# A change to a kernel

A Trainium2 kernel in raw Bass. Each change is traced through the code before it is run; then its result is given, and at the end why.

## The inputs

The reference program's inputs, by name, type and shape:

~~~text
dense_ctx: float32 [1024, 16]
ids: int32 [1024, 32]
tbl_0: float32 [1250, 64]
tbl_1: float32 [12500, 64]
tbl_2: float32 [12500, 64]
tbl_3: float32 [1250, 64]
tbl_4: float32 [125000, 64]
tbl_5: float32 [1250, 64]
tbl_6: float32 [1000, 64]
tbl_7: float32 [12500, 64]
tbl_8: float32 [12500, 64]
tbl_9: float32 [1250, 64]
tbl_10: float32 [12500, 64]
tbl_11: float32 [1250, 64]
tbl_12: float32 [125000, 64]
tbl_13: float32 [125000, 64]
tbl_14: float32 [1000, 64]
tbl_15: float32 [1000, 64]
tbl_16: float32 [12500, 64]
tbl_17: float32 [1000, 64]
tbl_18: float32 [12500, 64]
tbl_19: float32 [1000, 64]
tbl_20: float32 [12500, 64]
tbl_21: float32 [1000, 64]
tbl_22: float32 [1250, 64]
tbl_23: float32 [1000, 64]
tbl_24: float32 [1250, 64]
tbl_25: float32 [1250, 64]
tbl_26: float32 [1000, 64]
tbl_27: float32 [1000, 64]
tbl_28: float32 [1250, 64]
tbl_29: float32 [1000, 64]
tbl_30: float32 [1000, 64]
tbl_31: float32 [1000, 64]
W_top1: float32 [512, 512]
b_top1: float32 [512]
W_top2: float32 [512, 256]
b_top2: float32 [256]
W_top3: float32 [256, 1]
L0_rec_kernel: float32 [64, 496, 64]
~~~

## The kernel

This version passes the check below.

~~~python
import numpy as np
import concourse.bass as bass
from concourse import mybir
from contextlib import ExitStack
BATCH, FIELDS, EMBED, DENSE = 1024, 32, 64, 16
PAIRS = FIELDS * (FIELDS - 1) // 2
HID1, HID2 = 512, 256
P = 128
TILES = FIELDS // 2
SIZE = 256
BLOCKS = BATCH // SIZE
SUBS = SIZE // P
K_ORDER = []
for tile in range(TILES):
    K_ORDER += [((tile, s), (tile, s + 1)) for s in range(0, tile - 1, 2)]
    if tile % 4 == 3:
        K_ORDER.append(((tile - 2, tile - 3), (tile, tile - 1)))
    if tile % 8 == 7:
        K_ORDER.append((tile, None))
NK = len(K_ORDER)
IN_PASSES = [((tile, 0), (tile, 1)) for tile in range(2, TILES)]
DOUBLES = [double for double in K_ORDER if double not in IN_PASSES]
ND = len(DOUBLES)
QUADS = ND // 2
SLOTS = 16
ZGROUPS, ZROWS = 2, 4
NP = len(IN_PASSES) // 2 * SUBS
SUMS = 16
assert NK == 62 and ND == 48 and QUADS == 24 and NP == 14 and len(IN_PASSES) * 8 + DENSE == P
def k_of(d):
    return K_ORDER.index(DOUBLES[d])
def self_tile(tile, bank, half, side):
    return tile - 7 + 4 * side + 2 * bank + half
def z_row(d, bank, half, side):
    q, first = divmod(d, 2)
    column_tile = 32 * (2 * first + bank)
    return (side, column_tile + 2 * q + half) if q < SLOTS else (2, column_tile + 16 * side + 2 * (q - SLOTS) + half)
def pass_row(tile, bank, field):
    return 8 * (tile - 2) + 4 * bank + field
def tile_of(d):
    return DOUBLES[d][0] if DOUBLES[d][1] is None else DOUBLES[d][1][0]
def pass_of(j):
    return 2 + 2 * (j // SUBS), j % SUBS
URING, PRING, CRING, RING, LANES = 3, 8, 3, 8, 8
BURST = 4
def quads_behind(n):
    return range(max(0, n // 2 - 3), n // 2 - 1) if n % BURST == BURST - 1 else range(0)
LOOKED_UP = BLOCKS * TILES
SMALL, CHUNKS = 1000, 8
PART = SMALL // CHUNKS
BY_VECTOR = 6
BY_SCALAR = CHUNKS - BY_VECTOR
SPLIT = ((0, 112), (112, PART))
FIELD_AT = list(range(FIELDS))
for here, there in ((4, 14), (5, 15), (7, 17), (8, 19), (9, 21)):
    FIELD_AT[here], FIELD_AT[there] = there, here
FRONT = (2, 3, 0, 1, 4)
BY_PRODUCT = tuple(m for m, tile in enumerate(FRONT) if tile >= 2)
PRODUCTS, FIRST_SMALL = len(BY_PRODUCT), 4
def tile_at(m):
    b, tile = divmod(m, TILES)
    return b, FRONT[tile] if b == 0 and tile < len(FRONT) else tile
IN_Z_PS = BY_PRODUCT[1:]
def copied_first(m):
    return max([n + 1 for n in range(m) if (n in IN_Z_PS) == (m in IN_Z_PS)], default=0) if m < len(FRONT) else m
def rows_needed(b, tile):
    return b * TILES + max(FRONT.index(t) if b == 0 and t in FRONT else t for t in range(tile + 1)) + 1
def lane_count(m):
    return 32 * SUBS * (m // LANES + (m % LANES not in BY_PRODUCT))
AHEAD = 30
SPACED = 12
def pieces_in_front(m):
    return max(0, (4 * m - AHEAD) * (ND + NP) // (4 * TILES))
K_FIRST = [min(d for d, double in enumerate(K_ORDER) if (double[1] or double)[0] == tile) for tile in range(2, TILES)] + [NK]
K_AFTER_TILE = [max(0, tile - 3) for tile in range(2, TILES)]
START, GATHER, LANDING = 3.2, 1.25, 2.35
PIECE, QUAD, TURN, TRANSPOSE, COPY, FOLD, FILL, PRODUCT, COMPARE = 0.87, 0.87, 0.17, 0.33, 0.55, 0.5, 0.23, 3.5, 3.8
class Plan:
    def __init__(self):
        self.order, self.before, self.behind, self.quads, self.sums, self.folded = [], [], [], [], [], []
        self.fill = [0] * LOOKED_UP
        self.now, self.copied, self.issued, self.there, self.done, self.here = 5.6, 0, START, [], [], []
        self.open, self.passes, self.summed, self.folds, self.doubles, self.through, self.marks = [], 0, [], 0, 0, [0], [(0, 0, 0)]
        while self.doubles < BLOCKS * ND:
            self.step()
        while self.open:
            self.add_sums(SUMS, 0)
    def landed(self, m):
        while len(self.there) <= m:
            n = len(self.there)
            if n in BY_PRODUCT:
                self.there.append(6.0 + COMPARE * (tile_at(n)[1] - 1) - PRODUCT)
                continue
            self.issued = max(self.issued, self.done[n - RING] if n >= RING else 0, self.through[pieces_in_front(n)]) + 2 * SUBS * GATHER
            self.there.append(self.issued - GATHER + LANDING)
        return self.there[m]
    def count(self):
        m = len(self.done)
        return 2 if m >= TILES and m % 2 == 0 else 1
    def next_there(self):
        return self.landed(len(self.done) + self.count() - 1)
    def left(self):
        n = self.doubles
        while n < BLOCKS * ND and rows_needed(n // ND, tile_of(n % ND)) <= len(self.done):
            n += 1
        return n - self.doubles
    def pass_there(self):
        b, j = divmod(self.passes, NP)
        return b < BLOCKS and len(self.open) < CRING and rows_needed(b, pass_of(j)[0] + 1) <= len(self.done)
    def transpose(self, into):
        m, count = len(self.done), self.count()
        if self.next_there() > self.now:
            if m < len(FRONT) and m not in BY_PRODUCT:
                self.fill[m] = int(0.8 * (self.next_there() - self.now) / FILL)
            self.now = self.next_there()
        into.append((m, count))
        if m in BY_PRODUCT:
            self.now = max(self.now + PRODUCT, 6.0 + COMPARE * (tile_at(m)[1] - 1))
        else:
            self.now += TURN + TRANSPOSE * count
        self.done += [self.now] * count
        self.copied = self.now + COPY
    def step(self):
        left, more = self.left(), len(self.done) < LOOKED_UP
        if more and (left == 0 or left == 1 and len(self.done) < TILES):
            if self.next_there() > self.now and self.pass_there():
                self.add_pass()
                return
            self.transpose(self.here)
            if left == 0:
                if self.left() and self.pass_there():
                    self.add_pass()
                if len(self.done) < TILES or not self.left():
                    return
        self.add_double()
    def append(self, what):
        self.order.append(what)
        self.before.append(self.here)
        self.here = []
        self.behind.append([])
        self.quads.append(range(0))
        self.sums.append([])
        self.folded.append(None)
        self.now += PIECE
        self.through.append(self.now + PIECE)
        self.mark()
        self.add_sums(6 if len(self.open) == CRING or self.doubles >= (BLOCKS - 1) * ND else 4, 2)
    def mark(self, quads=0):
        self.marks.append((self.now, len(self.order), quads or self.marks[-1][2]))
    def in_front(self, m, part):
        first, last = (next(mark[0] for mark in self.marks if mark[1] == n * (ND + NP)) for n in (1, BLOCKS))
        due = first + (last - first) / (4 * (LOOKED_UP - TILES)) * (4 * (m - TILES) - AHEAD + part)
        return max(mark for mark in self.marks if mark[0] <= max(0, due))
    def add_double(self):
        n = self.doubles
        b, d = divmod(n, ND)
        if self.left() and rows_needed(b, tile_of(d)) == len(self.done):
            self.now = max(self.now, self.copied)
        self.append((b, d, None))
        self.doubles += 1
        if n % BURST == BURST - 1:
            if self.pass_there():
                self.add_pass()
            if self.pass_there() and len(self.open) < 2:
                self.add_pass()
            if len(self.done) < LOOKED_UP and self.next_there() <= self.now - 1.5:
                self.transpose(self.behind[-1])
            self.quads[-1] = quads_behind(n)
            self.now += TURN
            for quad in self.quads[-1]:
                self.now += QUAD
                self.mark(quad + 1)
            self.now += TURN
            if self.summed and len(self.order) > self.summed[0] + 3:
                self.summed.pop(0)
                self.folded[-1] = self.folds
                self.folds += 1
                self.now += FOLD
    def add_pass(self):
        b, j = divmod(self.passes, NP)
        self.append((b, None, j))
        self.open.append([len(self.order) - 1, b, j, 0])
        self.passes += 1
    def add_sums(self, count, distance):
        while count > 0 and self.open and self.open[0][0] <= len(self.order) - 1 - distance:
            n, b, j, first = self.open[0]
            end = min(SUMS, first + count)
            count -= end - first
            self.sums[-1].append((b, j, first, end))
            self.open[0][3] = end
            if end == SUMS:
                self.open.pop(0)
                if j == NP - 1:
                    self.summed.append(len(self.order))
PLAN = Plan()
AT = {what: n for n, what in enumerate(PLAN.order)}
PIECES = len(PLAN.order)
SELFS = [(b, d) for b, d, _ in PLAN.order if d is not None and DOUBLES[d][1] is None]
assert PIECES == len(AT) == BLOCKS * (ND + NP) and PLAN.folds == BLOCKS
def tower(nc, ids, first_ids, tables, kern, dense, w1, b1, w2, b2, w3, out):
    f32, f32r, u32 = mybir.dt.float32, mybir.dt.float32r, mybir.dt.uint32
    ALU, ACT = mybir.AluOpType, mybir.ActivationFunctionType
    with ExitStack() as ctx:
        def sb(name, shape, dt=f32):
            return ctx.enter_context(nc.sbuf_tensor(name, shape, dt))
        def pb(name, shape):
            return ctx.enter_context(nc.psum_tensor(name, shape, f32))
        def sem(name):
            return ctx.enter_context(nc.semaphore(name))
        k_sb = sb("k_sb", [P, NK, 2, P])
        rows = sb("rows", [P, TILES, BATCH])
        nat = sb("nat", [P, RING, SUBS, P])
        nat01 = sb("nat01", [P, 2, SUBS, 2, P])
        prod = sb("prod", [P, PRING, 2, 2, SIZE])
        with nc.sbuf_tensor("id_row", [1, 2 * SIZE * PRODUCTS], f32r) as id_row, nc.sbuf_tensor("one_row", [1, PART], f32r) as one_row:
            pass
        pass_prod = sb("pass_prod", [P, CRING, 2, 2, SIZE])
        z_nat = sb("z_nat", [P, 2, SUBS, P])
        zT = sb("zT", [P, ZROWS, BATCH])
        by_self = sb("by_self", [P, 2, 2, SIZE])
        w3_sb = sb("w3_sb", [P, HID2 // P])
        b1_sb = sb("b1_sb", [P, HID1 // P])
        b2_sb = sb("b2_sb", [P, HID2 // P])
        y_sb = sb("y_sb", [P, BATCH // 4])
        ids_sb = sb("ids_sb", [P, BATCH // P * FIELDS], u32)
        ident = sb("ident", [P, P])
        row_number = sb("row_number", [P, CHUNKS])
        sel = sb("sel", [P, 62])
        zeros = sb("zeros", [P, P])
        w1_sb, w2_sb = rows[:, :, 0:P], rows[:, 0:HID1 * HID2 // P // P, P:2 * P]
        def cols_of(b):
            return slice(b * SIZE, (b + 1) * SIZE)
        k_flat = k_sb.rearrange("p d s n -> p (d s n)")
        small = [rows[0:PART, n, 2 * SIZE:] for n in range(4)]
        ones = [rows[0:PART, 4 + n, 2 * SIZE:] for n in range(12)] + [zT[0:PART, n, 2 * SIZE:] for n in range(4)]
        for t in range(2, PRODUCTS):
            spare = k_flat[0:PART, (NK - 20 * (t - 1)) * 2 * P:(NK - 20 * (t - 2)) * 2 * P].rearrange("p (x n) -> p x n", n=2 * SIZE)
            small += [spare[:, CHUNKS + h] for h in range(2)]
            ones += [spare[:, c] for c in range(CHUNKS)]
        small = [table.rearrange("p (c n) -> p c n", c=CHUNKS) for table in small]
        one_line = prod.rearrange("p r b s n -> p (r b s n)")[0:1]
        small_ids = one_line[:, 0:2 * SIZE * PRODUCTS].bitcast(u32)
        id_numbers = prod.rearrange("p r b s n -> p (r b s n)")[0:PART, 20 * SIZE:20 * SIZE + 2 * SIZE * PRODUCTS].rearrange("p (t n) -> p t n", t=PRODUCTS)
        one_line = one_line[:, 8 * SIZE:8 * SIZE + PART]
        def h1T(g, cols):
            return k_flat[:, g * BATCH + cols.start:g * BATCH + cols.stop]
        def h2T(g, cols):
            return k_flat[:, (4 + g) * BATCH + cols.start:(4 + g) * BATCH + cols.stop]
        u_ps = pb("u_ps", [P, URING, 2, 2, SIZE])
        t_ps = pb("t_ps", [P, 2, SUBS, P])
        z_ps = pb("z_ps", [P, 2, SIZE])
        id_ps = [u_ps[0:PART, URING - 1, n].rearrange("p h n -> p (h n)") for n in range(2)]
        u_flat = u_ps.rearrange("p r h s n -> p (r h) (s n)")
        def h_ps(n):
            return u_flat[:, n % 6, :]
        zeros_there = sem("zeros_there")
        ids_in, ident_zero, ident_ready = sem("ids_in"), sem("ident_zero"), sem("ident_ready")
        row_number_ready, ones_ready = sem("row_number_ready"), sem("ones_ready")
        distance_ready, ones_by_act = sem("distance_ready"), sem("ones_by_act")
        small_ids_in, small_table_in = sem("small_ids_in"), [sem(f"small_table_in{t}") for t in range(PRODUCTS)]
        one_line_ready, one_row_ready, ids_copied, id_row_ready, ids_spread = sem("one_line_ready"), sem("one_row_ready"), sem("ids_copied"), sem("id_row_ready"), sem("ids_spread")
        sel_zero, sel_ready = sem("sel_zero"), sem("sel_ready")
        gathered = [sem(f"gathered{s}") for s in range(LANES)]
        transposed, rows_ready, by_self_in = sem("transposed"), sem("rows_ready"), sem("by_self_in")
        k_in = [sem(f"k_in{n}") for n in range(TILES)]
        u_ready, prod_ready, summed, z_out = sem("u_ready"), sem("prod_ready"), sem("summed"), sem("z_out")
        z_zero, pass_summed, z_transposed, zT_out = sem("z_zero"), sem("pass_summed"), sem("z_transposed"), sem("zT_out")
        dense_in = [sem(f"dense_in{b}") for b in range(BLOCKS)]
        w1_in, w2_in, small_in = sem("w1_in"), sem("w2_in"), sem("small_in")
        h1_ps_ready, h1_ready, h2_ps_ready, h2_ready = sem("h1_ps_ready"), sem("h1_ready"), sem("h2_ps_ready"), sem("h2_ready")
        y_ps_ready, y_ready, stored = sem("y_ps_ready"), sem("y_ready"), sem("stored")
        def nat_of(m, s):
            b, tile = tile_at(m)
            return nat01[:, b % 2, s, tile, :] if tile < 2 else nat[:, m % RING, s, :]
        block_done = [max(AT[b, ND - 1, None], AT[b, None, NP - 1]) + 1 for b in range(BLOCKS)]
        block = ctx.enter_context(nc.Block())
        @block.gpsimd
        def _(pool):
            nc.gpsimd.memset(ident[:], 0.0).then_inc(ident_zero, 1)
            pool.wait_ge(ident_zero, 1)
            nc.gpsimd.affine_select(out=ident[:], in_=ident[:], compare_op=ALU.not_equal, fill=1.0, base=0,
                                    pattern=[[-1, P]], channel_multiplier=1).then_inc(ident_ready, 1)
            nc.gpsimd.iota(row_number[:], [[1, CHUNKS]], base=0, channel_multiplier=CHUNKS,
                           allow_small_or_imprecise_dtypes=True).then_inc(row_number_ready, 1)
            pool.wait_ge(ids_in, 16)
            for m in range(LOOKED_UP):
                if m in BY_PRODUCT:
                    continue
                b, tile = tile_at(m)
                if m >= LANES:
                    pool.wait_ge(transposed, m - LANES + 1)
                if tile == 0 and b >= 2:
                    pool.wait_ge(prod_ready, AT[b - 2, None, NP - 1] + 1)
                for n in range(SUBS):
                    for h in range(2):
                        if m < SPACED:
                            _, pieces, quads = PLAN.in_front(m, 2 * n + h)
                            if pieces:
                                pool.wait_ge(u_ready, pieces)
                            if quads:
                                pool.wait_ge(summed, quads)
                        else:
                            nc.gpsimd.memset(zeros[:], 0.0).then_inc(zeros_there, 1)
                            pool.wait_ge(zeros_there, 4 * (m - SPACED) + 2 * n + h + 1)
                        f = 2 * tile + h
                        col = (b * SUBS + n) * FIELDS + f
                        pool.indirect_dma_start(
                            nat_of(m, n)[:, h * EMBED:(h + 1) * EMBED], None, tables[f],
                            bass.IndirectOffsetOnAxis(ids_sb[:, col:col + 1], 0)).then_inc(gathered[m % LANES], 16)
            for m in range(LOOKED_UP - LANES, LOOKED_UP):
                pool.wait_ge(gathered[m % LANES], lane_count(m))
        @block.sync
        def _(sp):
            sp.dma_start(ids_sb[:], ids).then_inc(ids_in, 16)
            sp.dma_start(small_ids, first_ids).then_inc(small_ids_in, 16)
            def small_load(t):
                for h in range(2):
                    table = tables[FIRST_SMALL + 2 * t + h].rearrange("(p c) n -> p c n", c=CHUNKS)
                    for first, end in SPLIT:
                        sp.dma_start(small[2 * t + h][first:end], table[first:end]).then_inc(small_table_in[t], 16)
            for t in range(PRODUCTS):
                small_load(t)
            def by_self_load(n):
                b, d = SELFS[n]
                tile = DOUBLES[d][0]
                sp.wait_ge(rows_ready, b * TILES + tile + 1)
                if n > 0:
                    sp.wait_ge(prod_ready, AT[SELFS[n - 1] + (None,)] + 1)
                for bank in range(2):
                    for half in range(2):
                        t = self_tile(tile, bank, half, 0)
                        sp.dma_start(by_self[EMBED * half:EMBED * (half + 1), :, bank, :],
                                     rows[EMBED * (1 - bank):EMBED * (2 - bank), t:t + 5:4, cols_of(b)]).then_inc(by_self_in, 16)
            def dense_load(b):
                sp.dma_start(z_nat[:, b % 2, :, P - DENSE:P], dense[:, b * SUBS:(b + 1) * SUBS, :]).then_inc(dense_in[b], 16)
            for n, (first, end) in enumerate(zip(K_FIRST, K_FIRST[1:])):
                if K_AFTER_TILE[n] == 8:
                    by_self_load(0)
                if n == 0:
                    sp.wait_ge(gathered[FRONT.index(0)], lane_count(FRONT.index(0)))
                if K_AFTER_TILE[n]:
                    sp.wait_ge(transposed, K_AFTER_TILE[n])
                sp.dma_start(k_sb[:, first:end], kern[:, first:end]).then_inc(k_in[n + 2], 16)
            sp.dma_start(w3_sb[:], w3).then_inc(small_in, 16)
            sp.dma_start(b1_sb[:], b1).then_inc(small_in, 16)
            sp.dma_start(b2_sb[:], b2).then_inc(small_in, 16)
            sp.wait_ge(z_zero, 1)
            dense_load(0)
            dense_load(1)
            by_self_load(1)
            sp.wait_ge(prod_ready, block_done[0])
            sp.dma_start(w1_sb, w1).then_inc(w1_in, 16)
            sp.dma_start(w2_sb, w2).then_inc(w2_in, 16)
            for b in range(1, BLOCKS):
                by_self_load(2 * b)
                if b + 1 < BLOCKS:
                    sp.wait_ge(z_transposed, b)
                    dense_load(b + 1)
                by_self_load(2 * b + 1)
            sp.wait_ge(y_ready, 1)
            sp.dma_start(out.rearrange("o (k n) -> (o k) n", k=4), y_sb[0:P:32, :]).then_inc(stored, 16)
            sp.wait_ge(stored, 16)
        @block.scalar
        def _(act):
            def rows_out(m, count):
                b, tile = tile_at(m)
                act.wait_ge(transposed, m + count)
                if m in IN_Z_PS:
                    nc.scalar.activation(rows[:, tile, cols_of(b)], z_ps[:, 0], ACT.Copy).then_inc(rows_ready, 1)
                else:
                    nc.scalar.activation(rows[:, tile:tile + count, cols_of(b)],
                                         t_ps[:, 0:count].rearrange("p t n c -> p t (n c)"), ACT.Copy).then_inc(rows_ready, count)
            def add_along(b, j, first, end):
                tile, s = pass_of(j)
                if first == 0:
                    act.wait_ge(prod_ready, AT[b, None, j] + 1)
                for x in range(first, end):
                    bank, t, field = x // 8, x // 4 % 2, x % 4
                    row = pass_row(tile + t, bank, field)
                    of = pass_prod[:, (b * NP + j) % CRING, bank, t, field * EMBED:(field + 1) * EMBED]
                    op = nc.scalar.activation(of, of, ACT.Copy, accum_out=z_nat[:, b % 2, s, row:row + 1])
                if end == SUMS:
                    op.then_inc(pass_summed, 1)
            def z_evacuate(b, g):
                act.wait_ge(summed, b * QUADS + min(QUADS, (g + 1) * SLOTS))
                if g == 0:
                    nc.scalar.activation(zT[:, 0:2, cols_of(b)], z_ps[:], ACT.Copy).then_inc(z_out, 1)
                else:
                    nc.scalar.activation(zT[:, 2, cols_of(b)], z_ps[:, 0, :], ACT.Copy).then_inc(z_out, 1)
            def zT_evacuate(b):
                act.wait_ge(z_transposed, b + 1)
                nc.scalar.activation(zT[:, ZROWS - 1, cols_of(b)], t_ps[:, 0].rearrange("p n c -> p (n c)"), ACT.Copy).then_inc(zT_out, 1)
            act.wait_ge(ident_ready, 1)
            nc.scalar.activation(y_sb[:, 0:1], ident[:, 0:1], ACT.Copy)
            for t in range(PRODUCTS):
                act.wait_ge(ids_spread, t + 1)
                nc.scalar.activation(id_numbers[:, t], id_ps[t % 2], ACT.Copy).then_inc(ids_copied, 1)
            def make_ones(t):
                for c in range(BY_VECTOR, CHUNKS):
                    nc.scalar.activation(ones[t * CHUNKS + c], id_numbers[:, t], ACT.Abs, scale=-1.0, bias=row_number[0:PART, c:c + 1]).then_inc(distance_ready, 1)
                for c in range(BY_VECTOR, CHUNKS):
                    act.wait_ge(distance_ready, t * BY_SCALAR + c - BY_VECTOR + 1)
                    nc.scalar.activation(ones[t * CHUNKS + c], ones[t * CHUNKS + c], ACT.Relu, scale=-1.0, bias=1.0).then_inc(ones_by_act, 1)
            act.wait_ge(row_number_ready, 1)
            act.wait_ge(ids_copied, PRODUCTS)
            for t in range(2):
                make_ones(t)
            for n, (b, d, j) in enumerate(PLAN.order):
                for m, count in PLAN.before[n]:
                    if m == len(FRONT):
                        act.wait_ge(z_zero, 1)
                    rows_out(m, count)
                    if m in BY_PRODUCT[:-2]:
                        make_ones(BY_PRODUCT.index(m) + 2)
                for which in PLAN.sums[n]:
                    add_along(*which)
                for m, count in PLAN.behind[n]:
                    rows_out(m, count)
                for q in PLAN.quads[n]:
                    if q % QUADS in (SLOTS - 1, QUADS - 1):
                        z_evacuate(q // QUADS, q % QUADS // SLOTS)
                if PLAN.folded[n] is not None:
                    zT_evacuate(PLAN.folded[n])
            z_evacuate(BLOCKS - 1, ZGROUPS - 1)
            act.wait_ge(small_in, 48)
            def h1_out(n):
                m, cols = n % 4, slice(n // 4 * 512, (n // 4 + 1) * 512)
                act.wait_ge(h1_ps_ready, n + 1)
                nc.scalar.activation(h1T(m, cols), h_ps(n), ACT.Relu, bias=b1_sb[:, m:m + 1]).then_inc(h1_ready, 1)
            for n in range(8):
                h1_out(n)
            for n in range(4):
                m, cols = n % 2, slice(n // 2 * 512, (n // 2 + 1) * 512)
                act.wait_ge(h2_ps_ready, n + 1)
                nc.scalar.activation(h2T(m, cols), h_ps(8 + n), ACT.Relu, bias=b2_sb[:, m:m + 1]).then_inc(h2_ready, 1)
            act.wait_ge(y_ps_ready, 1)
            nc.scalar.activation(y_sb[0:97, :], h_ps(12)[0:97, 0:(BATCH // 4)], ACT.Copy).then_inc(y_ready, 1)
        @block.vector
        def _(dve):
            nc.vector.memset(one_line, 1.0).then_inc(one_line_ready, 1)
            nc.vector.memset(sel[:], 0.0).then_inc(sel_zero, 1)
            nc.vector.memset(z_nat[:], 0.0).then_inc(z_zero, 1)
            dve.wait_ge(one_line_ready, 1)
            nc.vector.tensor_copy(one_row[:], one_line).then_inc(one_row_ready, 1)
            dve.wait_ge(sel_zero, 1)
            nc.vector.memset(sel[0:EMBED, 30:31], 1.0).then_inc(sel_ready, 1)
            nc.vector.memset(sel[EMBED:P, 31:32], 1.0).then_inc(sel_ready, 1)
            dve.wait_ge(small_ids_in, 16)
            for t in range(PRODUCTS):
                part = slice(2 * SIZE * t, 2 * SIZE * (t + 1))
                nc.vector.tensor_copy(id_row[:, part], small_ids[:, part]).then_inc(id_row_ready, 1)
            dve.wait_ge(row_number_ready, 1)
            for n in range(PRODUCTS * CHUNKS):
                t, c = divmod(n, CHUNKS)
                if c >= BY_VECTOR:
                    continue
                dve.wait_ge(ids_copied, t + 1)
                for h in range(2):
                    half = slice(SIZE * h, SIZE * (h + 1))
                    nc.vector.tensor_scalar(ones[n][:, half], id_numbers[:, t, half], row_number[0:PART, c:c + 1], None, ALU.is_equal).then_inc(ones_ready, 1)
            def multiply_double(n, b, d):
                u, a = u_ps[:, n % URING], b * ND + d
                to = prod[:, a % PRING]
                dve.wait_ge(u_ready, n + 1)
                if a >= PRING:
                    dve.wait_ge(summed, (a - PRING) // 2 + 1)
                one, two = DOUBLES[d]
                if two is not None:
                    by = rows[:, one[1]:two[1] + 1:two[1] - one[1], cols_of(b)]
                    nc.vector.tensor_tensor(to, u, by.unsqueeze(1).to_broadcast([P, 2, 2, SIZE]), ALU.mult).then_inc(prod_ready, 1)
                else:
                    dve.wait_ge(by_self_in, 64 * (SELFS.index((b, d)) + 1))
                    nc.vector.tensor_tensor(to, u, by_self.rearrange("p s b n -> p b s n"), ALU.mult).then_inc(prod_ready, 1)
            def multiply_pass(n, b, j):
                u, k = u_ps[:, n % URING], b * NP + j
                dve.wait_ge(u_ready, n + 1)
                if k >= CRING:
                    dve.wait_ge(pass_summed, k - CRING + 1)
                by = nat01[:, b % 2, pass_of(j)[1]].rearrange("p t n -> p (t n)").unsqueeze(1).unsqueeze(1)
                nc.vector.tensor_tensor(pass_prod[:, k % CRING], u, by.to_broadcast([P, 2, 2, SIZE]), ALU.mult).then_inc(prod_ready, 1)
            for n, (b, d, j) in enumerate(PLAN.order):
                if d is not None:
                    multiply_double(n, b, d)
                else:
                    multiply_pass(n, b, j)
        @block.tensor
        def _(pe):
            def fill(n, count):
                if count and n >= URING:
                    pe.wait_ge(prod_ready, n - URING + 1)
                for _ in range(count):
                    nc.tensor.matmul(u_ps[:, n % URING, 0, 0, 0:P], ident[:], ident[:], start=True, stop=True)
            def transpose(m, count, folds):
                for t in range(m, m + count):
                    pe.wait_ge(gathered[t % LANES], lane_count(t))
                pe.wait_ge(rows_ready, copied_first(m))
                if folds:
                    pe.wait_ge(zT_out, folds)
                for t in range(count):
                    for s in range(SUBS):
                        op = nc.tensor.transpose(t_ps[:, t, s, :], nat_of(m + t, s), ident[:])
                op.then_inc(transposed, count)
            def spread_ids(t):
                pe.wait_ge(id_row_ready, t + 1)
                if t >= 2:
                    pe.wait_ge(ids_copied, t - 1)
                nc.tensor.matmul(id_ps[t % 2], one_row[:], id_row[:, 2 * SIZE * t:2 * SIZE * (t + 1)], start=True, stop=True).then_inc(ids_spread, 1)
            def look_up(m):
                t = tile_at(m)[1] - 2
                place = z_ps[:, 0] if m in IN_Z_PS else t_ps[:, 0].rearrange("p s n -> p (s n)")
                pe.wait_ge(small_table_in[t], 16 * len(SPLIT) * 2)
                if copied_first(m):
                    pe.wait_ge(rows_ready, copied_first(m))
                for c in range(CHUNKS):
                    for h in range(2):
                        if c < BY_VECTOR:
                            pe.wait_ge(ones_ready, 2 * (t * BY_VECTOR + c) + h + 1)
                        else:
                            pe.wait_ge(ones_by_act, t * BY_SCALAR + c - BY_VECTOR + 1)
                        op = nc.tensor.matmul(place[EMBED * h:EMBED * (h + 1)], small[2 * t + h][:, c],
                                              ones[t * CHUNKS + c][:, SIZE * h:SIZE * (h + 1)], start=c == 0, stop=c == CHUNKS - 1)
                op.then_inc(transposed, 1)
            def fold(b, tiles):
                pe.wait_ge(pass_summed, (b + 1) * NP)
                pe.wait_ge(dense_in[b], 16)
                pe.wait_ge(rows_ready, tiles)
                if b > 0:
                    pe.wait_ge(zT_out, b)
                for s in range(SUBS):
                    op = nc.tensor.transpose(t_ps[:, 0, s, :], z_nat[:, b % 2, s, :], ident[:])
                op.then_inc(z_transposed, 1)
            def interact(n, b, d):
                if n >= URING:
                    pe.wait_ge(prod_ready, n - URING + 1)
                pe.wait_ge(rows_ready, rows_needed(b, tile_of(d)))
                for side in range(2):
                    u = u_ps[:, n % URING, :, side, :]
                    if DOUBLES[d][1] is not None:
                        tile = DOUBLES[d][side][0]
                        for h in range(2):
                            part = slice(EMBED * h, EMBED * (h + 1))
                            op = nc.tensor.matmul(u[:, h, :], k_sb[part, k_of(d), side, :], rows[part, tile, cols_of(b)], start=True, stop=True)
                    else:
                        for turn in range(2):
                            for h in range(2):
                                half = turn ^ h
                                tile = self_tile(DOUBLES[d][0], h, half, side)
                                part, into = slice(EMBED * h, EMBED * (h + 1)), slice(EMBED * half, EMBED * (half + 1))
                                op = nc.tensor.matmul(u[into, h, :], k_sb[part, k_of(d), side, into],
                                                      rows[part, tile, cols_of(b)], start=True, stop=True)
                op.then_inc(u_ready, 1)
            def interact_pass(n, b, j):
                first, s = pass_of(j)
                at = b * SIZE + s * P
                if n >= URING:
                    pe.wait_ge(prod_ready, n - URING + 1)
                pe.wait_ge(rows_ready, rows_needed(b, first + 1))
                for t in range(2):
                    k = K_ORDER.index(((first + t, 0), (first + t, 1)))
                    for h in range(2):
                        part = slice(EMBED * h, EMBED * (h + 1))
                        op = nc.tensor.matmul(u_ps[:, n % URING, h, t, :], rows[part, first + t, at:at + P],
                                              k_sb[part, k].rearrange("p s n -> p (s n)"), start=True, stop=True)
                op.then_inc(u_ready, 1)
            def add_up(quad):
                b, q = divmod(quad, QUADS)
                g, slot = divmod(q, SLOTS)
                if slot == 0 and (b, g) != (0, 0):
                    pe.wait_ge(z_out, b * ZGROUPS + g)
                pe.wait_ge(prod_ready, AT[b, 2 * q + 1, None] + 1)
                a, last = 2 * quad, slot == SLOTS - 1 or q == QUADS - 1
                if g == 0:
                    for k in range(4):
                        op = nc.tensor.matmul(z_ps[32 * k:32 * k + 32, :, :], sel[:, 30 - 2 * slot:62 - 2 * slot],
                                              prod[:, (a + k // 2) % PRING, k % 2], start=slot == 0, stop=last)
                else:
                    for side in range(2):
                        row = 16 * side + 2 * slot
                        for k in range(4):
                            op = nc.tensor.matmul(z_ps[32 * k:32 * k + 32, 0, :], sel[:, 30 - row:62 - row],
                                                  prod[:, (a + k // 2) % PRING, k % 2, side], start=slot == side == 0, stop=last and side == 1)
                op.then_inc(summed, 1)
            pe.wait_ge(ident_ready, 1)
            pe.wait_ge(one_row_ready, 1)
            fill(0, 4)
            for t in range(PRODUCTS):
                spread_ids(t)
            pe.wait_ge(sel_ready, 2)
            k_here, tiles, folds = 1, 0, 0
            for n, (b, d, j) in enumerate(PLAN.order):
                for m, count in PLAN.before[n]:
                    fill(n, PLAN.fill[m])
                    if m in BY_PRODUCT:
                        look_up(m)
                    else:
                        transpose(m, count, folds)
                    tiles += count
                needed = tile_of(d) if d is not None else pass_of(j)[0] + 1
                while k_here < needed:
                    k_here += 1
                    pe.wait_ge(k_in[k_here], 16)
                if d is not None:
                    interact(n, b, d)
                else:
                    interact_pass(n, b, j)
                for m, count in PLAN.behind[n]:
                    transpose(m, count, folds)
                    tiles += count
                for quad in PLAN.quads[n]:
                    add_up(quad)
                if PLAN.folded[n] is not None:
                    fold(PLAN.folded[n], tiles)
                    folds += 1
            for quad in range(BLOCKS * QUADS - BURST // 2, BLOCKS * QUADS):
                add_up(quad)
            def h1_product(n):
                m, cols = n % 4, slice(n // 4 * 512, (n // 4 + 1) * 512)
                for r in range(ZROWS):
                    op = nc.tensor.matmul(h_ps(n), w1_sb[:, r * (HID1 // P) + m, :], zT[:, r, cols], start=r == 0, stop=r == ZROWS - 1)
                op.then_inc(h1_ps_ready, 1)
            pe.wait_ge(w1_in, 16)
            pe.wait_ge(z_out, (BLOCKS - 2) * ZGROUPS)
            pe.wait_ge(zT_out, BLOCKS - 2)
            pe.wait_ge(prod_ready, PIECES)
            for n in range(4):
                h1_product(n)
            pe.wait_ge(z_out, BLOCKS * ZGROUPS)
            pe.wait_ge(zT_out, BLOCKS)
            for n in range(4, 8):
                if n >= 6:
                    pe.wait_ge(h1_ready, n - 5)
                h1_product(n)
            pe.wait_ge(w2_in, 16)
            for n in range(4):
                m, cols = n % 2, slice(n // 2 * 512, (n // 2 + 1) * 512)
                pe.wait_ge(h1_ready, max(4 * (n // 2 + 1), n + 3))
                for g in range(HID1 // P):
                    op = nc.tensor.matmul(h_ps(8 + n), w2_sb[:, g * (HID2 // P) + m, :], h1T(g, cols), start=g == 0, stop=g == HID1 // P - 1)
                op.then_inc(h2_ps_ready, 1)
            pe.wait_ge(small_in, 48)
            for g in range(HID2 // P):
                for k in range(4):
                    if k % 2 == 0:
                        pe.wait_ge(h2_ready, k + g + 1)
                    op = nc.tensor.matmul(h_ps(12)[32 * k:32 * k + 1, 0:(BATCH // 4)], w3_sb[:, g:g + 1], h2T(g, slice(k * (BATCH // 4), (k + 1) * (BATCH // 4))),
                                          start=g == 0, stop=g == HID2 // P - 1)
            op.then_inc(y_ps_ready, 1)
def kernel(**inputs):
    import concourse.bacc as bacc
    from concourse.bass_utils import run_bass_kernel_spmd
    nc = bacc.Bacc("TRN2", target_bir_lowering=False, num_devices=1)
    arrays = {}
    def dram(name, a):
        a = np.ascontiguousarray(a)
        arrays[name] = a
        return nc.dram_tensor(name, a.shape, mybir.dt.from_np(a.dtype), kind="ExternalInput").ap()
    k_in = np.asarray(inputs["L0_rec_kernel"])
    w1_in = np.asarray(inputs["W_top1"])
    first = [r * (2 * FIELDS - r - 1) // 2 - r - 1 for r in range(FIELDS)]
    k_rows = np.zeros((2, EMBED, NK, 2, 2, EMBED), k_in.dtype)
    w1_rows = np.zeros((ZROWS, P, HID1), w1_in.dtype)
    for k, double in enumerate(K_ORDER):
        for side in range(2):
            for bank in range(2):
                for half in range(2):
                    if double[1] is not None:
                        tile, s = double[side]
                        moves, other = FIELD_AT[2 * tile + bank], FIELD_AT[2 * s + half]
                    else:
                        t = self_tile(double[0], bank, half, side)
                        moves, other = FIELD_AT[2 * t + bank], FIELD_AT[2 * t + 1 - bank]
                    pair = first[min(moves, other)] + max(moves, other)
                    k_rows[bank, :, k, side, half] = k_in[:, pair] if moves > other else k_in[:, pair].T
                    if double in DOUBLES:
                        w1_rows[z_row(DOUBLES.index(double), bank, half, side)] = w1_in[pair]
                    else:
                        w1_rows[ZROWS - 1, pass_row(tile, bank, 2 * s + half)] = w1_in[pair]
    w1_rows[ZROWS - 1, P - DENSE:P] = w1_in[PAIRS:]
    ids = np.asarray(inputs["ids"])[:, FIELD_AT]
    first_ids = ids[0:SIZE, FIRST_SMALL:FIRST_SMALL + 2 * PRODUCTS].T.reshape(1, -1).view(np.uint32)
    ids = ids.reshape(BATCH // P, P, FIELDS).transpose(1, 0, 2).reshape(P, -1).view(np.uint32)
    args = [dram("ids", ids), dram("first_ids", first_ids), [dram(f"tbl_{f}", np.asarray(inputs[f"tbl_{f}"])) for f in FIELD_AT],
            dram("kern", k_rows.reshape(P, NK, 2, P)), dram("dense", np.asarray(inputs["dense_ctx"]).reshape(BATCH // P, P, DENSE).transpose(1, 0, 2)),
            dram("w1", w1_rows.transpose(1, 0, 2).reshape(P, -1, P)), dram("b1", np.asarray(inputs["b_top1"]).reshape(-1, P).T),
            dram("w2", np.asarray(inputs["W_top2"]).reshape(-1, P, HID2).transpose(1, 0, 2).reshape(P, -1, P)),
            dram("b2", np.asarray(inputs["b_top2"]).reshape(-1, P).T),
            dram("w3", np.asarray(inputs["W_top3"]).reshape(-1, P).T)]
    out = nc.dram_tensor("out", (1, BATCH), mybir.dt.float32, kind="ExternalOutput").ap()
    tower(nc, *args, out)
    r = run_bass_kernel_spmd(nc, [arrays], core_ids=[0])
    return r.results[0]["out"].reshape(BATCH, 1)
~~~

## The check

Each version is built for the chip and then run in the instruction-level simulator with its race detector on. The run must end, and the outputs must be finite and agree with the reference within bounds. A version can fail by a data race, a semaphore race, a deadlock, NaN or inf, wrong values, a read of memory that it has not written, or a refusal by the build. The simulator fills memory that was never written with NaN and refuses most reads of bytes that still belong to an earlier tile.

## Change 1, to the kernel above

~~~diff
--- before.py
+++ after.py
@@ -68,7 +68,7 @@
 def lane_count(m):
     return 32 * SUBS * (m // LANES + (m % LANES not in BY_PRODUCT))
 AHEAD = 30
-SPACED = 12
+RUNS_FROM, FIRST_BURST, IN_RUN, PER_BURST, PAUSE = 14, 2, 4, 5, 4
 def pieces_in_front(m):
     return max(0, (4 * m - AHEAD) * (ND + NP) // (4 * TILES))
 K_FIRST = [min(d for d, double in enumerate(K_ORDER) if (double[1] or double)[0] == tile) for tile in range(2, TILES)] + [NK]
@@ -195,6 +195,12 @@
 PLAN = Plan()
 AT = {what: n for n, what in enumerate(PLAN.order)}
 PIECES = len(PLAN.order)
+LAST_PIECE = [n for n, (_, d, _) in enumerate(PLAN.order) if len(PLAN.quads[n])]
+def run_of(m, part):
+    if m < RUNS_FROM:
+        return None, None
+    burst, place = divmod(4 * (m - RUNS_FROM) + part, PER_BURST)
+    return FIRST_BURST + burst, place
 SELFS = [(b, d) for b, d, _ in PLAN.order if d is not None and DOUBLES[d][1] is None]
 assert PIECES == len(AT) == BLOCKS * (ND + NP) and PLAN.folds == BLOCKS
 def tower(nc, ids, first_ids, tables, kern, dense, w1, b1, w2, b2, w3, out):
@@ -283,6 +289,7 @@
             nc.gpsimd.iota(row_number[:], [[1, CHUNKS]], base=0, channel_multiplier=CHUNKS,
                            allow_small_or_imprecise_dtypes=True).then_inc(row_number_ready, 1)
             pool.wait_ge(ids_in, 16)
+            pauses = 0
             for m in range(LOOKED_UP):
                 if m in BY_PRODUCT:
                     continue
@@ -293,15 +300,20 @@
                     pool.wait_ge(prod_ready, AT[b - 2, None, NP - 1] + 1)
                 for n in range(SUBS):
                     for h in range(2):
-                        if m < SPACED:
+                        burst, place = run_of(m, 2 * n + h)
+                        if burst is None:
                             _, pieces, quads = PLAN.in_front(m, 2 * n + h)
                             if pieces:
                                 pool.wait_ge(u_ready, pieces)
                             if quads:
                                 pool.wait_ge(summed, quads)
-                        else:
-                            nc.gpsimd.memset(zeros[:], 0.0).then_inc(zeros_there, 1)
-                            pool.wait_ge(zeros_there, 4 * (m - SPACED) + 2 * n + h + 1)
+                        elif place in (0, IN_RUN):
+                            for _ in range(PAUSE):
+                                pauses += 1
+                                nc.gpsimd.memset(zeros[:], 0.0).then_inc(zeros_there, 1)
+                                pool.wait_ge(zeros_there, pauses)
+                            if place == 0:
+                                pool.wait_ge(u_ready, LAST_PIECE[burst] - 1)
                         f = 2 * tile + h
                         col = (b * SUBS + n) * FIELDS + f
                         pool.indirect_dma_start(
~~~

### Trace

1. Hunks in order.
 a. `SPACED = 12` becomes `RUNS_FROM, FIRST_BURST, IN_RUN, PER_BURST, PAUSE = 14, 2, 4, 5, 4`. Only the gpsimd gather loop used `SPACED`.
 b. `LAST_PIECE` lists the positions in `PLAN.order` whose `PLAN.quads[n]` is not empty. `run_of(m, part)` maps a gather to a burst and a place.
 c. `pauses = 0` is a Python counter for `zeros_there`.
 d. The gather loop: up to m = 13 the `in_front` waits apply. From m = 14 there are pauses of four memsets on `zeros` at places 0 and 4, and at place 0 a wait on `u_ready` for `LAST_PIECE[burst] - 1`. No buffer, PSUM bank or shape changes.

2. Pauses. Each memset of `zeros` increments `zeros_there` by 1, and `pool.wait_ge(zeros_there, pauses)` follows at once with the exact running total. Does a memset overlap the one before on the same bytes? No: every memset is followed by its own wait, including the last before the next gather. Only gpsimd increments this semaphore, so the count cannot be met by anything else. `zeros` is read by nobody.

3. m = 12 and 13 now take the `in_front` branch. `in_front(12, 0)` gives due = first + rate × (4·(12−16) − 30), which lies before the end of block 0, like the values for m < 12 but later. For m = 13, part 3: 4·(−3) − 30 + 3 = −39 gathers before the first block ends. The rate is three blocks' time over 192 gathers, so about 0.32 piece each and a mark near 62·(1 − 39/64) ≈ 24 pieces. Is m = 13 transposed before that? Doubles of tile 13 start at d = 29, with passes among the pieces before it, so the forced place is later than piece 29. The early transposition is held by the plan's `landed`, with `pieces_in_front(13)` = 22·62//64 = 21 plus about 7 µs. These two look safe.

4. Buffer protection. Does a gather still wait for its slot? `pool.wait_ge(transposed, m - LANES + 1)` and the `prod_ready` wait for `nat01` remain in front of the parts. Removing the spacing memsets takes no such protection away. The waits for `ids_in` and for the lanes at the end also stay.

5. Range of `LAST_PIECE`. `quads_behind(n)` for n = 3 is range(0, 0), for n = 7 range(0, 2), for n = 11 range(2, 4), up to n = 191, range(92, 94). So entry i belongs to the burst that ends with global double 4i + 7, and there are 47 entries. The last gather, m = 63 part 3, has index 4·49 + 3 = 199, giving burst 2 + 39 = 41, inside the list. The entry's position is that of the double or of a pass appended after it, so `LAST_PIECE[i]` ≥ position of double 4i + 7.

6. Can the wait at place 0 require a piece that itself needs the gather? The number of doubles in each tile is needed. From `K_ORDER` without `IN_PASSES`: tile 3 has 1, tile 4 has 1, tile 5 has 1, tile 6 has 2, tile 7 has 4, tiles 8 and 9 have 3 each, tile 10 has 4, tiles 11, 12 and 13 have 5 each, tile 14 has 6, tile 15 has 8. The sum is 48, as `ND` asserts. So the first double of tile 8 is d = 9, of tile 14 is d = 34, of tile 15 is d = 40.

7. First trip: m = 14, part 0, index 0, burst 2, double 15. Tile 14's first double is 34, so the wait is met well before a forced transposition. An earlier one is held by `pieces_in_front(14)` = 25 pieces in the plan, beyond the position of double 15 minus 1. No cycle there.

8. Middle trips, tile 9 of each block, since tiles 8 and 9 are transposed as a pair: `count` returns 2 for even m ≥ 16.
 Block 1, m = 25: index 47, burst 11, double 51. Forced before double 48 + 9 = 57. Clear.
 Block 2, m = 41: index 111, burst 24, double 103. Forced before 105. Close, but the required pieces end before double 105.
 The wait advances 5 gathers per burst, while a block takes 64 gathers in 12 bursts, 5.33 per burst. The gathers thus fall behind the pieces with each block.

9. Block 3, m = 57, tile 9. Its gathers have indices 4·43 = 172 to 175. Part 3 has index 175 = 35·5 + 0, so burst 37 and place 0. The code then runs `pool.wait_ge(u_ready, LAST_PIECE[37] - 1)`. Entry 37 is the burst ending with double 4·37 + 7 = 155, so `LAST_PIECE[37]` is at least the position of double 155, and that is at least two past the position of double 153. The wait therefore needs `u_ready` ≥ pos(153) + 1, meaning that double 153 has been produced.

10. What does double 153 need? It is b = 3, d = 9, the first double of tile 8. `rows_needed(3, 8)` = 48 + 8 + 1 = 57, so the plan must have transposed m = 56 before it. `left` is 0 at that double until `done` exceeds 56. With 56 tiles done the count is 2, so `transpose(56, 2, folds)` stands in the tensor stream before double 153, or earlier still. It starts with `for t in range(m, m + count): pe.wait_ge(gathered[t % LANES], lane_count(t))`, and for t = 57 that is lane 1, 64·7 = 448. Lane 1 gets gathers from m = 9, 17, 25, 33, 41, 49, 57: seven times four gathers times 16. All four gathers of m = 57 are needed, part 3 included.

11. The cycle: gpsimd waits for `u_ready` from double 153 before issuing the last gather of m = 57; tensor waits for that gather before it reaches double 153. Neither can be released, since `u_ready` comes only from the tensor queue and lane 1 only from the gpsimd queue. Could a smaller `u_ready` suffice through the `- 1`? No: passes among the pieces only increase `LAST_PIECE[37]`, and two doubles already stand between.

12. Could something fail earlier? m = 55 part 1, index 165, waits for burst 35, double 147, while tiles 6 and 7 are forced before double 147. With passes between, this might already block, which would be the same kind of failure. No race precedes it, because the added waits only delay gathers and slot protection stays.

13. Forecast: the run stops in block 3, at the latest at tile 9, with gpsimd and tensor waiting on each other. This follows from counts alone and holds on every schedule.

Verdict before the run: it deadlocks (chance of passing: 3 in 100).

### Result

The version deadlocked.

~~~text
DeadlockException: Deadlock detected!
simulate(): machine quiescent with 5 timeline(s) still parked — deadlock:
  Core 0: PE waits for PL, PL waits for PE.
  Core 0: PE is stuck at I-5573 (EventSemaphore, just before kernel.py:513): gathered7 (Sem126) is 400 and must be >= 448. PL I-1347 (DMACopy, kernel.py:319) would add 16, but comes 1 instruction after I-1346, where PL is stuck; 6 more instructions would add to it.
  Core 0: PL is stuck at I-1346 (RegisterMove, just before kernel.py:319): u_ready (Sem146) is 192 and must be >= 193. PE I-5583 (Matmult, kernel.py:574) would add 1, but comes 9 instructions after I-5573, where PE is stuck; 55 more instructions would add to it.
  Core 0: SP is stuck at I-1668 (EventSemaphore, just before kernel.py:344): rows_ready (Sem128) is 54 and must be >= 56. ACT I-2557 (Activation, kernel.py:383) would add 2, but comes 1 instruction after I-2556, where ACT is stuck; 4 more instructions would add to it.
  Core 0: DVE is stuck at I-3437 (EventSemaphore, just before kernel.py:492): u_ready (Sem146) is 192 and must be >= 193. PE I-5583 (Matmult, kernel.py:574) would add 1, but comes 9 instructions after I-5573, where PE is stuck; 55 more instructions would add to it.
  Core 0: ACT is stuck at I-2556 (EventSemaphore, just before kernel.py:383): transposed (Sem127) is 54 and must be >= 56. PE I-5577 (Matmult, kernel.py:513) would add 2, but comes 4 instructions after I-5573, where PE is stuck; 4 more instructions would add to it.
~~~

## Trying a fix

Step 12 names the place: at m = 55 part 1, PL waits for `u_ready` 193 at 192, while PE waits for `gathered7` 448 at 400. A repair must bound each run wait by the pieces ahead of m's own transposition, which covers later tiles too.

~~~diff
--- before.py
+++ after.py
@@ -197,4 +197,7 @@
 PIECES = len(PLAN.order)
 LAST_PIECE = [n for n, (_, d, _) in enumerate(PLAN.order) if len(PLAN.quads[n])]
+LEAD = 8
+PIECES_AHEAD = {t: n + late for n in range(PIECES) for late, group in enumerate((PLAN.before[n], PLAN.behind[n]))
+                for m, count in group for t in range(m, m + count)}
 def run_of(m, part):
     if m < RUNS_FROM:
@@ -314,5 +317,5 @@
                                 pool.wait_ge(zeros_there, pauses)
                             if place == 0:
-                                pool.wait_ge(u_ready, LAST_PIECE[burst] - 1)
+                                pool.wait_ge(u_ready, min(LAST_PIECE[burst] - 1, PIECES_AHEAD[m] - LEAD))
                         f = 2 * tile + h
                         col = (b * SUBS + n) * FIELDS + f
~~~

At m = 55 the bound is 192 - 8 = 184, which PE reaches before that transposition. Every other run wait likewise needs only pieces ahead of its tile, whose transpositions use earlier gathers. The pauses and burst waits stay where they were reachable, and `transposed` and `prod_ready` still guard the buffers. The new risks are a tile missing from the dictionary, though the plan places all 64, or a race in the unsimulated tail. Chance of passing: 94 in 100.

The patched version passed the check.

The run confirms that the bounded waits remove the deadlock and that the dictionary holds every m it looks up; the patched version was not run on a chip. The forecast's "stay where they were reachable" is too strong: the pauses stay, but `LEAD = 8` also lowers a wait that was reachable with fewer than eight pieces to spare, which gives up its burst position. The `in_front` waits before m = 14 have no such bound.

## Why change 1 failed

A wait on the consumer's count may ask only for pieces ahead of the transposition that needs the gather. At the even m = 54 `count()` returns 2, so the pair needs both tiles' gathers before double 147, the first of tile 6.

Before the change, gathers from m = 12 waited only for their memsets and buffers. The Trainium skill's page on debugging hangs names unsatisfiable waits, so a chip would hang too.

The trace in hindsight. Steps 8 to 11 found the mechanism, but followed it at m = 57. The run stopped earlier, at the place step 12 left open: "this might already block". It does: m = 54 and 55 are transposed as a pair with 192 pieces ahead, and piece 192 behind them, whose increment the message places at kernel.py:574 in `interact_pass`, is a pass in front of double 147. The wait for 193 needs that pass, so both the pairing and the passes matter. Step 13's "at the latest at tile 9" holds. The m = 57 cycle itself was never reached in the failing version; in the patched version its wait is bounded too.

Step 3 is false in "about 0.32 piece each": three blocks are 186 pieces over 192 gathers, about 0.97, which its own 24 pieces uses. Its "about 7 µs" is the plan's own estimate: 5 for the four gathers, 1.1 from `LANDING - GATHER`, and the extra `PIECE` of 0.87 in `through`. No wait in the kernel enforces that time, but the run got past m = 13.

The deciding counts in steps 5, 6, 9 and 10 hold.

To carry over. When a prefetch loop gains waits on the consumer's progress, compare both rates over the whole run and test the last block, counting tiles that the consumer takes in pairs. A fixed step of 5 per burst against a demand of 64 in 12 passes early blocks and deadlocks late.
